# A change to a kernel

A Trainium2 kernel in Tile. Each change is traced through the code before it is run; then its result is given, and at the end why.

## The inputs

From the reference program:

~~~python
kernel_name = 'mk_xattn_seq_d2_seqx_r4_21ef65'
~~~

The reference program's inputs, by name, type and shape:

~~~text
x: float32 [4, 512, 320]
ctx_2048: float32 [4, 1024, 512]
fside_S_0: float32 [512]
L0_xattn_W_q: float32 [320, 320]
L0_xattn_W_k: float32 [512, 320]
L0_xattn_W_v: float32 [512, 320]
L0_xattn_W_k_ip: float32 [512, 320]
L0_xattn_W_v_ip: float32 [512, 320]
L0_xattn_W_out: float32 [320, 320]
L0_xattn_b_out: float32 [320]
L1_xattn_Wq: float32 [320, 320]
L1_xattn_Wk: float32 [320, 512]
L1_xattn_Wv: float32 [320, 512]
L1_xattn_Wk_ip: float32 [320, 512]
L1_xattn_Wv_ip: float32 [320, 512]
L1_xattn_Wo: float32 [320, 320]
L1_xattn_bo: float32 [320]
~~~

## The kernel

This version passes the check below. Parts that the changes do not touch are left out, as marked.

~~~python
from collections import deque
from contextlib import ExitStack
import numpy as np
import concourse.bacc as bacc
import concourse.bass as bass
import concourse.tile as tile
from concourse import mybir
from concourse._compat import with_exitstack
from concourse.bass_utils import run_bass_kernel_spmd
from concourse.masks import make_identity
F32 = mybir.dt.float32
AF = mybir.ActivationFunctionType
ALU = mybir.AluOpType
AX = mybir.AxisListType
PSUM = bass.MemoryType.PSUM
DRAM = bass.MemoryType.DRAM
P = 128
B, S, C = 4, 512, 320
T, E = 1024, 512
H, D = 20, 16
NIP = 4
NTXT0 = T - NIP
NTXT1 = 77
ST = S // P
TT = T // P
EC = E // P
CK = ((0, 128), (128, 128), (256, 64))
NC = len(CK)
HG = H // 4
TURNS = [(b, s) for b in range(B) for s in range(ST)]
NP = H // 2
NQ = ST * HG
QT = 256
V0W = D + NIP + 1
V1W = D + 1
V1P = H * V1W + 15
V1Q = 4 * V1W + 15
EH = E // 2
WIN = EH + V0W
TH = TT // 2
NEVER = -1e30
ZW = 32
ATTN_SCALE = 0.25
SEM_SCALE = 0.5
EPS2 = 1e-24
@with_exitstack
def xattn_pair(ctx_stack: ExitStack, tc: tile.TileContext, a: dict, out: bass.AP):
    nc = tc.nc
    def pool(name, bufs, **kw):
        return ctx_stack.enter_context(tc.tile_pool(name=name, bufs=bufs, **kw))
    cst = pool("cst", 1)
    big = pool("big", 1)
    wts = pool("wts", 2)
    ep = pool("ep", 8)
    e1p = pool("e1p", 6)
    st2 = pool("st2", 2)
    st3 = pool("st3", 3)
    dr = pool("dr", 3, space=DRAM)
    ps_sc = pool("ps_sc", 2, space=PSUM)
    ps_qs = pool("ps_qs", 1, space=PSUM)
    ps_tp = pool("ps_tp", 1, space=PSUM)
    def mm(out, lhsT, rhs, start, stop, on=False):
        tc.keep_in_program_order(nc.tensor.matmul(out, lhsT=lhsT, rhs=rhs, start=start, stop=stop, skip_group_check=on))
    def tr(out, in_, ident):
        tc.keep_in_program_order(nc.tensor.transpose(out, in_, ident))
    ending = [False]
    idle = [True]
    turn_of = [0]
    def tp(name):
        turn_of[0] += 1
        if idle[0] and turn_of[0] % 4:
            return ps_qs.tile([P, 512], F32, tag=f"qs{turn_of[0] % 4 - 1}", name=name)
        return ps_tp.tile([P, 512], F32, tag="tp", name=name)
    copies = [0]
    def evac(o, i):
        copies[0] += 1
        if copies[0] % 2:
            nc.vector.tensor_copy(o, i)
        else:
            nc.scalar.copy(o, i)
    ident = cst.tile([P, P], F32, name="ident")
    make_identity(nc, ident)
    kq = [cst.tile([P, T], F32, name=f"kq{l}") for l in range(2)]
    qq = [cst.tile([P, P], F32, name=f"qq{l}") for l in range(2)]
    zz = [cst.tile([P, ZW], F32, name=f"zz{l}") for l in range(2)]
    xv = {n: cst.tile([P, TH, V0W + EH + V0W], F32, name=f"xv_{n}") for n in ("11", "21", "t3", "t4")}
    xs = {n: cst.tile([P, TH, EH], F32, name=f"xs_{n}") for n in ("22", "t1", "t2")}
    own = cst.tile([H * NIP, H, D], F32, name="own")
    mask = cst.tile([P, TT + 1], F32, name="mask")
    last = cst.tile([P, 2], F32, name="last")
    drop = cst.tile([P, 1], F32, name="drop")
    wq = [cst.tile([P, NC, C], F32, name=f"wq{i}") for i in range(2)]
    wo0 = cst.tile([P, NC, C], F32, name="wo0")
    wo1 = cst.tile([P, NC, C], F32, name="wo1")
    bo = [cst.tile([P, C], F32, name=f"bo{i}") for i in range(2)]
    spat = cst.tile([P, ST], F32, name="spat")
    def load_chunks(t, name):
        for c, (c0, n) in enumerate(CK):
            nc.sync.dma_start(t[:n, c, :], a[name][c0 : c0 + n, :])
    def load_x(b, s, ns, pl, tag):
        t = pl.tile([P, ns, C], F32, tag=tag, name=f"{tag}_{b}_{s}")
        nc.sync.dma_start(t, a["x"][b, s * P : (s + ns) * P, :].rearrange("(t p) c -> p t c", p=P))
        return t
    recent = []
    def load_w(b, *names):
        for k, t in recent:
            if k == (b, names):
                return t
        t = wts.tile([P, EC, C + NIP], F32, tag="w", name=f"{'_'.join(names)}_{b}_{len(recent)}_{turn_of[0]}")
        for i, name in enumerate(names):
            src = a[name].rearrange("(n p) c -> p n c", p=P)
            if len(names) == 1:
                nc.sync.dma_start(t[:, :, 0:C], src)
            else:
                nc.sync.dma_start(t[:, :, i * 64 : i * 64 + 64], src[:, :, 2 * P : C])
        if names == ("L0_xattn_W_v",):
            nc.gpsimd.tensor_copy(t[:, :, C:], ipnT[:, :, b * NIP : (b + 1) * NIP])
        recent.append(((b, names), t))
        del recent[:-2]
        return t
    for w in (*wq, wo0, wo1):
        nc.vector.memset(w[64:, NC - 1, :], 0.0)
    load_chunks(wq[0], "L0_xattn_W_q")
    nc.scalar.dma_start(bo[0], a["L0_xattn_b_out"].partition_broadcast(P))
    for l in range(2):
        nc.vector.memset(zz[l], 0.0)
    nc.gpsimd.memset(last, 1.0)
    nc.gpsimd.memset(last[:, 1:2], -1.0)
    nc.gpsimd.affine_select(out=last, in_=last, compare_op=ALU.is_ge, fill=0.0, base=P - NIP - 1,
                            pattern=[[0, 2]], channel_multiplier=-1)
    nc.gpsimd.memset(drop, 0.0)
    nc.gpsimd.affine_select(out=drop, in_=drop, compare_op=ALU.is_ge, fill=NEVER, base=P - NIP - 1,
                            pattern=[[0, 1]], channel_multiplier=-1)
    for n in ("21", "t4"):
        nc.gpsimd.memset(xv[n], 0.0)
    nc.gpsimd.memset(xs["22"], 0.0)
    nc.gpsimd.memset(mask, 1.0)
    nc.gpsimd.affine_select(out=mask[:, 0:1], in_=mask[:, 0:1], compare_op=ALU.is_ge, fill=0.0, base=NTXT1 - 1,
                            pattern=[[0, 1]], channel_multiplier=-1)
    nc.gpsimd.affine_select(out=mask[:, 1:2], in_=mask[:, 1:2], compare_op=ALU.is_ge, fill=0.0, base=-NTXT1,
                            pattern=[[0, 1]], channel_multiplier=1)
    nc.gpsimd.memset(own, 1.0)
    nc.gpsimd.affine_select(out=own, in_=own, compare_op=ALU.is_ge, fill=0.0, base=0,
                            pattern=[[-NIP, H], [0, D]], channel_multiplier=1)
    nc.gpsimd.affine_select(out=own, in_=own, compare_op=ALU.is_ge, fill=0.0, base=NIP - 1,
                            pattern=[[NIP, H], [0, D]], channel_multiplier=-1)
    ipnT = cst.tile([P, EC, B * NIP], F32, name="ipnT")
    def normalised_ip():
        ipraw = st2.tile([B * NIP, E], F32, tag="pc", name="ipraw")
        for b in range(B):
            nc.scalar.dma_start(ipraw[b * NIP : (b + 1) * NIP, :], a["ctx_2048"][b, NTXT0:T, :])
        ipsq = st2.tile([B * NIP, E], F32, tag="pc", name="ipsq")
        ipn = cst.tile([B * NIP, 1], F32, name="ipn")
        nc.scalar.activation(ipsq, ipraw, AF.Square, accum_out=ipn)
        nc.vector.tensor_scalar(ipn, ipn, EPS2, None, ALU.max)
        ipl = cst.tile([B * NIP, 1], F32, name="ipl")
        nc.scalar.activation(ipl, ipn, AF.Sqrt)
        ipr = cst.tile([B * NIP, 1], F32, name="ipr")
        nc.vector.reciprocal(ipr, ipl)
        nc.vector.tensor_scalar(ipsq, ipraw, ipr, None, ALU.mult)
        pt = tp("pt_ipn")
        for e in range(EC):
            tr(pt[:, e * 16 : (e + 1) * 16], ipsq[:, e * P : (e + 1) * P], ident[:16, :16])
        nc.vector.tensor_copy(ipnT.rearrange("p e n -> p (e n)"), pt[:, 0 : EC * 16])
    class Batch:
        pass
    def zero_below(t):
        nc.gpsimd.memset(t[64:, NC - 1, :], 0.0)
        return t
    def transposed_x(src, ns, name, tag):
        n = ns * P
        t = zero_below(big.tile([P, NC, n], F32, tag=tag, name=name))
        def part(chunks):
            pt = tp(f"pt_{name}_{chunks[0]}")
            for k, c in enumerate(chunks):
                c0, m = CK[c]
                for j in range(ns):
                    tr(pt[:m, k * n + j * P : k * n + (j + 1) * P], src[:, j, c0 : c0 + m], ident)
            k = len([c for c in chunks if c < NC - 1])
            if k:
                evac(t[:, 0:k, :], pt[:, 0 : k * n].rearrange("p (c s) -> p c s", c=k))
            if NC - 1 in chunks:
                evac(t[:64, NC - 1, :], pt[:64, k * n : (k + 1) * n])
        return t, [lambda c=c: part(c) for c in (((0, 1), (2,)) if ns == 2 else ((0, 1, 2),))]
    def queries(t, ns, w, dst, name, tag):
        n = ns * P
        o = st2.tile([P, NC, n], F32, tag=tag, name=f"qs_{name}")
# ... lines 188 to 202 left out
    def projections(b):
        z = Batch()
        z.kd = [dr.tile([C, T], F32, tag=f"k{l}", name=f"kd{l}_{b}") for l in range(2)]
        z.v0d = dr.tile([P, TT, H * V0W], F32, tag="v0", name=f"v0d_{b}")
        z.v1d = dr.tile([P, TT + 1, V1P], F32, tag="v1", name=f"v1d_{b}")
        z.q0d = dr.tile([C, S], F32, tag="q0", name=f"q0d_{b}")
        z.q1d = {}
        z.td = [dr.tile([P, TH, EH], F32, tag=f"t{i}", name=f"td{i}_{b}") for i in range(4)]
        z.xr = {}
        steps = []
        def quarter(n):
            tiles = (n, n + TH)
            box = {}
            def buffer(tag, shape):
                pl = big if b else ep if tag == "raw" else e1p
                return pl.tile(shape, F32, tag=tag if b else {"raw": "e0", "cT": "e1"}[tag], name=f"{tag}_{b}_{n}")
            def load():
                box["raw"] = buffer("raw", [P, 2, E])
                for i, t in enumerate(tiles):
                    nc.sync.dma_start(box["raw"][:, i, :], a["ctx_2048"][b, t * P : (t + 1) * P, :])
                box["cT"] = buffer("cT", [P, EC, QT])
            def turn(half):
                if half == 0:
                    load()
                pt = tp(f"pt_cT_{b}_{n}_{half}")
                for e in range(2):
                    ee = 2 * half + e
                    for i in range(2):
                        tr(pt[:, e * QT + i * P : e * QT + (i + 1) * P], box["raw"][:, i, ee * P : (ee + 1) * P], ident)
                evac(box["cT"][:, 2 * half : 2 * half + 2, :].rearrange("p e t -> p (e t)"), pt)
            def sums():
                x = [[box["raw"][:, i, k * EH : (k + 1) * EH] for k in range(2)] for i in range(2)]
                t = [st2.tile([P, 2, EH], F32, tag="vst", name=f"sums{k}_{b}_{n}") for k in range(2)]
                (t1, t2), (t3, t4) = [(u[:, 0, :], u[:, 1, :]) for u in t]
                one, minus = (last[:, 0:1], last[:, 1:2]) if n == TH - 1 else (1.0, -1.0)
                nc.vector.tensor_tensor(t1, x[0][1], x[0][0], ALU.subtract)
                nc.vector.scalar_tensor_tensor(t2, x[1][1], one, t1, ALU.mult, ALU.subtract)
                nc.vector.scalar_tensor_tensor(t3, x[1][1], minus, x[0][1], ALU.mult, ALU.add)
                nc.vector.scalar_tensor_tensor(t4, x[1][0], one, t2, ALU.mult, ALU.subtract)
                for i in range(4):
                    nc.sync.dma_start(z.td[i][:, n, :], t[i // 2][:, i % 2, :])
            def key_parts(l):
                if l == 0:
                    m = QT if n < TH - 1 else QT - NIP
                    return (("L0_xattn_W_k", 0, m),) + ((("L0_xattn_W_k_ip", m, QT),) if m < QT else ())
                m = 0 if n else NTXT1
                return ((("L1_xattn_Wk", 0, m),) if m > 0 else ()) + (("L1_xattn_Wk_ip", m, QT),)
            def keys(l):
# ... lines 251 to 257 left out
                kst = st2.tile([P, 2, QT], F32, tag="kst", name=f"kst{l}_{b}_{n}")
# ... lines 259 to 262 left out
            def last_keys():
# ... lines 264 to 270 left out
                kst = st2.tile([P, QT], F32, tag="kst", name=f"kst_{b}_{n}")
# ... lines 272 to 276 left out
            def values0(i):
                t = tiles[i]
                w = load_w(b, "L0_xattn_W_v")
                pt = tp(f"pt_v0_{b}_{t}")
                for e in range(EC):
                    mm(pt[:, 0 : C + NIP], box["cT"][:, e, i * P : (i + 1) * P], w[:, e, :], e == 0, e == EC - 1)
                v = st2.tile([P, H, V0W], F32, tag="vst", name=f"v0_{b}_{t}")
                nc.gpsimd.memset(v[:, :, V0W - 1 : V0W], 1.0)
                nc.scalar.copy(v[:, :, 0:D], pt[:, 0:C].rearrange("p (h d) -> p h d", h=H))
                nc.vector.tensor_copy(v[:, :, D : D + NIP], pt[:, C : C + NIP].unsqueeze(1).to_broadcast([P, H, NIP]))
                nc.sync.dma_start(z.v0d[:, t, :], v.rearrange("p h w -> p (h w)"))
            def values1(t, src, w):
                pt = tp(f"pt_v1_{b}_{t}")
                for e in range(EC):
                    mm(pt[:, 0:C], src[:, e, :], w[:, e, 0:C], e == 0, e == EC - 1)
                v = st2.tile([P, V1P], F32, tag="vst", name=f"v1_{b}_{t}")
                heads = v[:, 0 : H * V1W].rearrange("p (h w) -> p h w", h=H)
                nc.gpsimd.memset(v[:, H * V1W : V1P], 0.0)
                nc.gpsimd.tensor_copy(heads[:, :, D], mask[:, t : t + 1].to_broadcast([P, H]))
                evac(heads[:, :, 0:D], pt[:, 0:C].rearrange("p (h d) -> p h d", h=H))
                nc.sync.dma_start(z.v1d[:, t, :], v)
            def values1_first(i):
                w = load_w(b, ("L1_xattn_Wv", "L1_xattn_Wv_ip")[i])
                m = big.tile([P, EC, P], F32, tag="raw", name=f"ctx_{b}_{i}")
                nc.gpsimd.memset(m, 0.0)
                lo, hi = ((0, NTXT1), (NTXT1, P))[i]
                nc.gpsimd.tensor_copy(m[:, :, lo:hi], box["cT"][:, :, lo:hi])
                values1(i, m, w)
            def values1_tile(i):
                t = tiles[i]
                values1(t + 1, box["cT"][:, :, i * P : (i + 1) * P], load_w(b, "L1_xattn_Wv_ip"))
            def values_ip():
                w = load_w(b, "L0_xattn_W_v_ip")
                z.vip = st2.tile([H * NIP, C], F32, tag="vip", name=f"vip_{b}")
                rep = big.tile([P, EC, H, NIP], F32, tag="xin", name=f"iprep_{b}")
                nc.gpsimd.tensor_copy(rep, box["cT"][:, :, QT - NIP : QT].unsqueeze(2).to_broadcast([P, EC, H, NIP]))
                pt = tp(f"pt_vip_{b}")
                for e in range(EC):
                    mm(pt[: H * NIP, 0:C], rep[:, e].rearrange("p h n -> p (h n)"), w[:, e, 0:C], e == 0, e == EC - 1)
                nc.vector.tensor_tensor(z.vip, pt[: H * NIP, 0:C], own.rearrange("p h d -> p (h d)"), ALU.mult)
            v1 = [lambda: values1_tile(0), lambda: values1_tile(1)]
            if n == 0:
                v1[0:1] = [lambda: values1_first(0), lambda: values1_first(1)]
            return [[lambda: turn(0), lambda: (turn(1), sums())], [lambda: keys(0)], [last_keys],
                    [lambda: values0(0), lambda: values0(1)], [values_ip] if n == 3 else [], [lambda: keys(1)], v1]
        def query_steps(s):
            hold = {}
            def first():
                t, hold["x"] = transposed_x(load_x(b, s, 2, big, "xin"), 2, f"xT0_{b}_{s}", "raw")
                hold["q"] = queries(t, 2, wq[0], z.q0d[:, s * P : (s + 2) * P], f"q0_{b}_{s}", "kst")
                hold["x"][0]()
            return [first, lambda: hold["x"][1](), lambda: hold["q"][0](), lambda: hold["q"][1]()]
        quarters = [quarter(n) for n in range(4)]
        q0 = query_steps(0) + query_steps(2)
        if b:
            return z, [f for kinds in quarters for kind in kinds for f in kind] + q0
        turns, keys0, last_k, v0, vip, keys1, v1 = [[f for kind in kinds for f in kind] for kinds in zip(*quarters)]
        return z, (turns, keys0 + last_k + q0, v0 + vip, keys1 + v1)
    G = [(turn, g) for turn in range(len(TURNS)) for g in range(HG)]
    stops = [0]
    late = deque()
    proj = deque()
    l1 = deque()
    wait_pv = deque()
    ew = deque()
    def load_quad(l, z, turn, g):
        s = TURNS[turn][1]
        q = z.q1d[turn] if l else z.q0d[:, s * P : (s + 1) * P]
        for r in range(4):
            c = 64 * g + D * r
            nc.sync.dma_start(qq[l][32 * r : 32 * r + D, :], q[c : c + D, :])
            nc.sync.dma_start(kq[l][32 * r : 32 * r + D, :], z.kd[l][c : c + D, :])
    def fill(l, c, m, name):
        pl, tag = (e1p, "e1") if l and not ending[0] else (ep, "e0")
        ps = [ps_sc.tile([P, 2, 512], F32, tag="sc", name=f"sc{name}_{c}_{i}") for i in range(2)]
        for j in range(TH):
            t = (TH * c + j) * P
            for r in range(4):
                mm(ps[r // 2][:, r % 2, j * P : (j + 1) * P], kq[l][32 * r : 32 * r + D, t : t + P],
                   qq[l][32 * r : 32 * r + D, :], True, True)
        lo, hi = (0, TH - c) if l == 0 else (1 - c, TH)
        e = []
        for i in range(2):
            e.append(pl.tile([P, 2, TH, P], F32, tag=tag, name=f"e{name}_{c}_{i}"))
            nc.scalar.copy(e[i].rearrange("p h t s -> p (h t s)"), ps[i].rearrange("p h n -> p (h n)"))
            nc.vector.tensor_reduce(m[:, c, 2 * i : 2 * i + 2, :],
                                    ps[i][:, :, lo * P : hi * P].rearrange("p h (t s) -> p h s t", s=P), AX.X, ALU.max)
        return e
    def spread(l, kinds, name):
        zt = st2.tile([P, ZW], F32, tag="zt", name=f"zt{name}")
        nc.vector.transpose(zt, zz[l])
        zd = dr.tile([4 * kinds, P], F32, tag=f"z{l}", name=f"zd{name}")
        for k in range(P // ZW):
            nc.sync.dma_start(zd[:, ZW * k : ZW * (k + 1)], zt[ZW * k : ZW * k + 4 * kinds, :])
        return zd
    def later(n, steps):
        ew.extend((stops[0] + n, f) for f in steps)
    def layer1(turn):
        b, s = TURNS[turn]
        z = zs[b]
        e1, ms, vq, box = {}, {}, {}, {}
        def name_of(g):
            return f"1_{turn}_{g}"
        def do_fill(g, c):
            if c and wait_pv and not ending[0]:
                while ew:
                    ew.popleft()[1]()
                wait_pv.popleft()[1]()
            if c == 0:
                ms[g] = big.tile([P, 2, 4, P], F32, tag="m1", name=f"m{name_of(g)}")
            e1[g, c] = fill(1, c, ms[g], name_of(g))
            if c == 0:
                vq[g] = st2.tile([P, TT + 1, V1Q], F32, tag="v1q", name=f"v1q_{turn}_{g}")
                nc.sync.dma_start(vq[g], z.v1d[:, :, g * 4 * V1W : g * 4 * V1W + V1Q])
            else:
                nc.vector.tensor_tensor(ms[g][:, 0], ms[g][:, 0], ms[g][:, 1], ALU.max)
                if g + 1 < HG:
                    load_quad(1, z, turn, g + 1)
        def do_max(g):
            m, name = ms.pop(g), name_of(g)
            ps = ps_sc.tile([P, 4, 2, P], F32, tag="sc", name=f"mx{name}")
            for h in range(4):
                tr(ps[:, h, 0, :], e1[g, 0][h // 2][:, h % 2, 0, :], ident)
                tr(ps[:, h, 1, :], m[:, 0, h, :], ident)
            of4 = ps.rearrange("p h k t -> p h (k t)")
            nc.vector.tensor_reduce(zz[1][:, 0:4], of4[:, :, NTXT1:], AX.X, ALU.max, negate=True)
            nc.vector.tensor_reduce(zz[1][:, 4:8], of4[:, :, 0:NTXT1], AX.X, ALU.max, negate=True)
            zd = spread(1, 2, name)
            bc = big.tile([P, 2, 4, P], F32, tag="bc1", name=f"bc{name}")
            ip, text = [zd[4 * k : 4 * k + 4, :] for k in range(2)]
            nc.sync.dma_start(bc[:, 1], ip.partition_broadcast(P))
            nc.sync.dma_start(bc[NTXT1:, 0], ip.partition_broadcast(P - NTXT1))
            nc.sync.dma_start(bc[0:NTXT1, 0], text.partition_broadcast(NTXT1))
            def do_exp(i, c):
                e = e1[g, c][i]
                own_bc = [bc[:, k, 2 * i : 2 * i + 2, :] for k in range(2)]
                eng = nc.gpsimd if i else nc.vector
                if c == 0:
                    nc.vector.tensor_tensor(e[:, :, 0, :], e[:, :, 0, :], own_bc[0], ALU.add)
                    eng.tensor_tensor(e[:, :, 1:, :], e[:, :, 1:, :], own_bc[1].unsqueeze(2).to_broadcast([P, 2, TH - 1, P]),
                                      ALU.add)
                else:
                    eng.tensor_tensor(e, e, own_bc[1].unsqueeze(2).to_broadcast([P, 2, TH, P]), ALU.add)
                flat = e.rearrange("p h t s -> p (h t s)")
                nc.scalar.activation(flat, flat, AF.Exp)
            later(1, [lambda i=i, c=c: do_exp(i, c) for c in range(2) for i in range(2)])
            wait_pv.append((stops[0] + 4, lambda: do_pv(g)))
        def do_pv(g):
            v, name = vq.pop(g), name_of(g)
            e = [e1.pop((g, c)) for c in range(2)]
            pv = tp(f"pv{name}")
            for r in range(4):
                mm(pv[32 * r : 32 * r + 32, P : 2 * P], v[:, 0, r * V1W : r * V1W + 32], e[0][r // 2][:, r % 2, 0, :],
                   True, True)
            for t in range(TT):
                for r in range(4):
                    mm(pv[32 * r : 32 * r + 32, 0:P], v[:, t + 1, r * V1W : r * V1W + 32],
                       e[t // TH][r // 2][:, r % 2, t % TH, :], t == 0, t == TT - 1)
            pc = st2.tile([P, 2 * P], F32, tag="pc", name=f"pc{name}")
            nc.scalar.copy(pc, pv[:, 0 : 2 * P])
            late.append(lambda: normalise(g, pc))
        def normalise(g, pc):
            if "oT" not in box:
                box["oT"] = zero_below(big.tile([P, NC, P], F32, tag="oT1", name=f"oT1_{turn}"))
            oT, name = box["oT"], name_of(g)
            d = big.tile([P, 2 * P], F32, tag="den", name=f"den{name}")
            nc.vector.stream_shuffle(d, pc, [D] * 32)
            nc.vector.reciprocal(d, d)
            nc.gpsimd.tensor_tensor(d, pc, d, ALU.mult)
            o = big.tile([P, P], F32, tag="oq", name=f"oq{name}")
            nc.gpsimd.tensor_tensor(o, d[:, 0:P], d[:, P:], ALU.add)
            for r in range(4):
                lo = 64 * (g % 2) + D * r
                nc.sync.dma_start(oT[lo : lo + D, g // 2, :], o[32 * r : 32 * r + D, :])
            if g == HG - 1:
                late.extend([lambda: None] * 2 + [lambda: project(oT)])
        def project(oT):
            pt = tp(f"pt_y1_{turn}")
            for c in range(NC):
                mm(pt[:, 0:C], oT[:, c, :], wo1[:, c, :], c == 0, c == NC - 1)
            y = big.tile([P, C], F32, tag="y", name=f"y1_{turn}")
            nc.vector.tensor_tensor(y, pt[:, 0:C], z.xr[turn][:, 0, :], ALU.add)
            nc.sync.dma_start(out[b, s * P : (s + 1) * P, :], y)
        z.q1d[turn] = dr.tile([C, P], F32, tag="q1", name=f"q1d_{turn}")
        t, (x_part,) = transposed_x(z.xr[turn], 1, f"xT1_{turn}", "xT1")
        (q_part,) = queries(t, 1, wq[1], z.q1d[turn], f"q1_{turn}", "qst")
        def second():
            q_part()
            zx = z.xr[turn][:, 0, :]
            nc.gpsimd.tensor_tensor(zx, zx, bo[1], ALU.add)
        def start():
            l1.append((lambda: load_quad(1, z, turn, 0), True))
            for g in range(HG):
                l1.extend([(lambda g=g: do_fill(g, 0), False), (lambda g=g: do_fill(g, 1), False),
                           (lambda g=g: do_max(g), False)])
            l1_free()
        late.extend([x_part, second, start])
    def l1_free():
        while l1 and l1[0][1]:
            l1.popleft()[0]()
    def l1_step():
        if l1:
            l1.popleft()[0]()
            l1_free()
    def values_step():
        if wait_pv and wait_pv[0][0] <= stops[0]:
            wait_pv.popleft()[1]()
    zs = {}
    es, ms, state = {}, {}, {}
    def of(turn):
        if turn not in state:
            state[turn] = {
                "pv": st2.tile([P, H, V0W], F32, tag="pv", name=f"pv0_{turn}"),
                "ss": st2.tile([P, H, 2], F32, tag="ss", name=f"ss0_{turn}"),
                "ips": st2.tile([P, H, NIP], F32, tag="ips", name=f"ips0_{turn}"),
            }
        return state[turn]
    def fill0(gi, c):
        if gi >= len(G):
            return
        name = f"0_{gi}"
        if c == 0:
            ms[gi] = big.tile([P, 2, 4, P], F32, tag="m0", name=f"m{name}")
        e = fill(0, c, ms[gi], name)
        for i in range(2):
            es[gi, i, c] = e[i]
        if c:
            m = ms[gi]
            nc.vector.tensor_tensor(m[:, 0], m[:, 0], m[:, 1], ALU.max)
            for i in range(2):
                x = m[:, 0, 2 * i : 2 * i + 2, :]
                nc.vector.scalar_tensor_tensor(x, x, drop[:, 0:1], e[i][:, :, TH - 1, :], ALU.add, ALU.max)
            if gi + 1 < len(G):
                turn, g = G[gi + 1]
                load_quad(0, zs[TURNS[turn][0]], turn, g)
    def max0(gi):
        if gi >= len(G):
            return
        turn, g = G[gi]
        name, m = f"0_{gi}", ms.pop(gi)
        pt = tp(f"mx{name}").rearrange("p (h t) -> p h t", h=4)
        for h in range(4):
            tr(pt[:, h, :], m[:, 0, h, :], ident)
        nc.vector.tensor_reduce(zz[0][:, 0:4], pt[:, :, 0 : P - NIP], AX.X, ALU.max, negate=True)
        nc.vector.tensor_copy(of(turn)["ips"][:, 4 * g : 4 * g + 4, :], pt[:, :, P - NIP :])
        zd = spread(0, 1, name)
        bc = big.tile([P, 4, P], F32, tag="bc0", name=f"bc{name}")
        nc.sync.dma_start(bc, zd.partition_broadcast(P))
        def do_exp(i, c):
            e, mine = es[gi, i, c], bc[:, 2 * i : 2 * i + 2, :]
            if c == 0:
                nc.vector.tensor_tensor(e, e, mine.unsqueeze(2).to_broadcast([P, 2, TH, P]), ALU.add)
            else:
                nc.vector.scalar_tensor_tensor(e[:, :, TH - 1, :], e[:, :, TH - 1, :], drop[:, 0:1], mine, ALU.add, ALU.add)
                nc.gpsimd.tensor_tensor(e[:, :, 0 : TH - 1, :], e[:, :, 0 : TH - 1, :],
                                        mine.unsqueeze(2).to_broadcast([P, 2, TH - 1, P]), ALU.add)
            flat = e.rearrange("p h t s -> p (h t s)")
            nc.scalar.activation(flat, flat, AF.Exp)
            if c == 0:
                nc.gpsimd.tensor_tensor(e[:, 1], e[:, 1], e[:, 0], ALU.subtract)
        later(1, [lambda i=i, c=c: do_exp(i, c) for i in range(2) for c in range(2)])
    WINDOWS = {"11": (0, V0W + WIN), "21": (V0W, V0W + WIN), "t3": (0, WIN), "t4": (0, WIN)}
    def load_block(n, b):
        src = a["ctx_2048"][b].rearrange("(t p) e -> p t e", p=P)
        if n in ("t1", "t2", "t3", "t4"):
            t = xv[n][:, :, V0W : V0W + EH] if n in xv else xs[n]
            nc.sync.dma_start(t, zs[b].td[int(n[1]) - 1])
            return
        t = xv[n][:, :, V0W : V0W + EH] if n in xv else xs[n]
        i, k = int(n[0]) - 1, int(n[1]) - 1
        src = src[:, i * TH : (i + 1) * TH, k * EH : (k + 1) * EH]
        if i:
            nc.sync.dma_start(t[:, 0 : TH - 1, :], src[:, 0 : TH - 1, :])
            nc.sync.dma_start(t[: P - NIP, TH - 1, :], src[: P - NIP, TH - 1, :])
        else:
            nc.sync.dma_start(t, src)
    def window(gi, i, n):
        if gi < len(G):
            turn, g = G[gi]
            b, t0 = TURNS[turn][0], 0 if n in ("11", "t3") else TH
            for k in {"11": (0, 1), "21": (0,)}.get(n, (1,)):
                h, lo = 4 * g + 2 * i + k, 0 if k else V0W + EH
                nc.sync.dma_start(xv[n][:, :, lo : lo + V0W], zs[b].v0d[:, t0 : t0 + TH, h * V0W : (h + 1) * V0W])
    class Unit:
        def __init__(self, gi, i):
            self.gi, self.i, self.name = gi, i, f"{gi}_{i}"
            turn, g = G[gi]
            self.b, self.w, self.h = TURNS[turn][0], of(turn), 4 * g + 2 * i
            self.next = (gi + i, 1 - i)
            self.final = i == 1 and gi + 1 < len(G) and TURNS[G[gi + 1][0]][0] != self.b
            self.bank = [f"qs{(2 * gi + i + k) % 3}" for k in range(3)]
            self.v1, self.c1, self.v2, self.c2 = slice(0, V0W), slice(V0W, WIN), slice(EH, WIN), slice(0, EH)
        def e(self, block):
            return es[self.gi, self.i, int(block[1]) - 1][:, int(block[0]) - 1]
        def psum(self, k):
            return ps_qs.tile([P, 512], F32, tag=self.bank[k], name=f"b{k}_{self.name}")
# ... lines 573 to 585 left out
        def sum2(self):
            self.s2 = st2.tile([P, TH, P], F32, tag="s2", name=f"s2_{self.name}")
            nc.gpsimd.tensor_tensor(self.s2, self.e("21"), self.e("22"), ALU.add)
        def square(self, x, r, k):
            junk = big.tile([P, EH], F32, tag="junk", name=f"junk{r}{k}_{self.name}")
            nc.scalar.activation(junk, x, AF.Square, accum_out=self.w["ss"][:, self.h + r, k : k + 1])
        def add_square(self, x, y, r, k):
            c = st2.tile([P, EH], F32, tag="c", name=f"c{r}{k}_{self.name}")
            nc.vector.tensor_tensor(c, x, y, ALU.add)
            self.square(c, r, k)
        def values(self, r):
            return self.w["pv"][:, self.h + r, :]
        def part0(self):
            self.b1, self.b2 = self.psum(0), self.psum(1)
            self.product(self.b1, "11", "11", True)
            p1 = big.tile([P, WIN], F32, tag="p1", name=f"p1_{self.name}")
            nc.scalar.copy(p1, self.b1[:, V0W : V0W + WIN])
            nc.gpsimd.tensor_tensor(self.e("11"), self.e("11"), self.s2, ALU.add)
            self.product(self.b2, "12", "21", True)
            nc.gpsimd.tensor_tensor(self.e("12"), self.e("12"), self.s2, ALU.subtract)
            self.add_square(self.b2[:, self.c2], p1[:, self.c2], 0, 0)
            nc.vector.tensor_tensor(self.values(0), self.b2[:, self.v2], p1[:, self.v2], ALU.add)
        def part1(self):
            self.b3 = self.psum(2)[:, 0:EH]
            self.product(self.b3, "11", "t1", True)
            self.p5 = big.tile([P, EH], F32, tag="p5", name=f"p5_{self.name}")
            nc.vector.tensor_copy(self.p5, self.b3)
            self.product(self.b1[:, self.c1], "s2", "t2", False)
            self.u = big.tile([P, EH], F32, tag="u", name=f"u_{self.name}")
            nc.scalar.copy(self.u, self.b1[:, self.c1])
        def part2(self):
            self.product(self.b3, "12", "22", False)
            self.add_square(self.b3, self.u, 0, 1)
            self.product(self.b1, "21", "t3", False)
            self.add_square(self.b1[:, self.c1], self.p5, 1, 1)
        def part3(self):
            self.product(self.b1, "22", "t4", False)
            self.square(self.b1[:, self.c1], 1, 0)
            nc.vector.tensor_copy(self.values(1), self.b1[:, self.v1])
    def finish(turn):
        b, s = TURNS[turn]
        w, z, name = state.pop(turn), zs[b], f"0_{turn}"
        def small(tag, shape):
            return (st2 if tag in ("pT", "oT") else big).tile(shape, F32, tag=tag, name=f"{tag}_{name}")
        def wide(t, n=NIP):
            return t.unsqueeze(2).to_broadcast([P, H, n])
        z.xr[turn] = xr = load_x(b, s, 1, st3, "xr")
# ... lines 633 to 652 left out
        mx = small("mx", [P, H])
# ... lines 654 to 662 left out
        of2, box = o.rearrange("p h d -> p (h d)"), {}
        def turn_ip():
            pt = tp(f"pt_p_{name}")
            tr(pt[: H * NIP, 0:P], pe.rearrange("p h n -> p (h n)"), ident)
            box["pT"] = small("pT", [H * NIP, P])
            nc.vector.tensor_copy(box["pT"], pt[: H * NIP, 0:P])
        def add_ip():
            pt = tp(f"pt_ip_{name}")
            mm(pt[:, 0:C], box["pT"], z.vip, True, True)
            nc.vector.tensor_tensor(of2, pt[:, 0:C], of2, ALU.add)
        def turn_out():
            pt = tp(f"pt_o_{name}")
            for c, (c0, n) in enumerate(CK):
                tr(pt[:n, c * P : (c + 1) * P], of2[:, c0 : c0 + n], ident)
            box["oT"] = zero_below(small("oT", [P, NC, P]))
            nc.vector.tensor_copy(box["oT"][:, 0:2].rearrange("p c s -> p (c s)"), pt[:, 0 : 2 * P])
            nc.vector.tensor_copy(box["oT"][:64, 2, :], pt[:64, 2 * P : 3 * P])
        def multiply():
            pt = tp(f"pt_y_{name}")
            for c in range(NC):
                mm(pt[:, 0:C], box["oT"][:, c, :], wo0[:, c, :], c == 0, c == NC - 1)
            nc.vector.tensor_tensor(xr[:, 0, :], pt[:, 0:C], xr[:, 0, :], ALU.add)
            layer1(turn)
        late.extend([lambda: None] * 2 + [turn_ip, add_ip, turn_out, multiply])
    z, (turns, scores, layer0, rest) = projections(0)
    zs[0] = z
# ... lines 689 to 691 left out
    for f in scores:
        f()
    load_quad(0, z, 0, 0)
    for f in layer0[:4]:
        f()
    load_chunks(wo0, "L0_xattn_W_out")
    load_chunks(wq[1], "L1_xattn_Wq")
    load_chunks(wo1, "L1_xattn_Wo")
    nc.sync.dma_start(bo[1], a["L1_xattn_bo"].partition_broadcast(P))
    nc.sync.dma_start(spat, a["fside_S_0"].rearrange("(t p) -> p t", p=P))
    fill0(0, 0)
    for f in layer0[4:6]:
# ... lines 704 to 710 left out
    for n in xv:
        window(0, 0, n)
    proj.extend(rest)
    while ew:
        ew.popleft()[1]()
    idle[0] = False
    def end_stop():
        stops[0] += 1
        for _ in range(2):
            if ew and ew[0][0] <= stops[0]:
                ew.popleft()[1]()
    def item():
        for q in (late, proj):
            if q:
                q.popleft()()
                break
    def stop(gi, k):
        item()
        if k == 3:
            max0(gi + 1)
        if k < 2:
            fill0(gi + 1, k)
        if k in ((0, 1, 3, 4, 5, 7) if ending[0] else (4, 5, 7)):
            l1_step()
        if k in (4, 6) or ending[0]:
            values_step()
        end_stop()
    units = {}
    def ahead(gi, i):
        if gi < len(G):
            units[gi, i] = Unit(gi, i)
            units[gi, i].sum2()
    ahead(0, 0)
    for gi, (turn, g) in enumerate(G):
        b, s = TURNS[turn]
        n = gi % NQ
        ending[0] = gi == len(G) - 1
        if n == 1 and b + 1 < B:
            zs[b + 1], steps = projections(b + 1)
            proj.extend(steps)
        if n == NQ - 2:
            while proj:
                proj.popleft()()
        for i in range(2):
            u = units.pop((gi, i))
            for k, part in enumerate((u.part0, u.part1, u.part2, u.part3)):
                part()
                stop(gi, 4 * i + k)
                if k == 2:
                    ahead(gi + i, 1 - i)
            for c in range(2):
                es.pop((gi, i, c))
        if g == HG - 1:
            finish(turn)
    idle[0] = True
    while late or l1 or wait_pv:
        if late:
            late.popleft()()
        l1_step()
        values_step()
        end_stop()
_INS = [
    "x", "ctx_2048", "fside_S_0",
    "L0_xattn_W_q", "L0_xattn_W_k", "L0_xattn_W_v", "L0_xattn_W_k_ip", "L0_xattn_W_v_ip", "L0_xattn_W_out",
    "L0_xattn_b_out",
    "L1_xattn_Wq", "L1_xattn_Wk", "L1_xattn_Wv", "L1_xattn_Wk_ip", "L1_xattn_Wv_ip", "L1_xattn_Wo", "L1_xattn_bo",
]
def kernel(**inputs):
    nc = bacc.Bacc("TRN2", target_bir_lowering=False, num_devices=1)
    arrays, aps = {}, {}
    for name in _INS:
# ... lines 782 to 786 left out
        aps[name] = nc.dram_tensor(f"in_{name}_dram", v.shape, mybir.dt.from_np(v.dtype), kind="ExternalInput").ap()
    out = nc.dram_tensor("out_dram", (B, S, C), F32, kind="ExternalOutput").ap()
    with tile.TileContext(nc) as tc:
        xattn_pair(tc, aps, out)
    r = run_bass_kernel_spmd(nc, [arrays], core_ids=[0])
    return r.results[0]["out_dram"]
~~~

## The check

Each version is built for the chip and then run in the instruction-level simulator with its race detector on. The run must end, and the outputs must be finite and agree with the reference within bounds. A version can fail by a data race, a semaphore race, a deadlock, NaN or inf, wrong values, a read of memory that it has not written, or a refusal by the build. The simulator fills memory that was never written with NaN and refuses most reads of bytes that still belong to an earlier tile. Tile gives a tile its slot at its first write; tiles of one tag take their slots in the order in which the code first writes them, while other ready work may be reordered; a deadlock over slots is found when the kernel is built.

## Change 1, to the kernel above

~~~diff
--- before.py
+++ after.py
@@ -28,6 +28,7 @@
 NC = len(CK)
 HG = H // 4
 TURNS = [(b, s) for b in range(B) for s in range(ST)]
+R_TXT, R_IP, R_ALL, KR = 16, 17, 18, 19
 NP = H // 2
 NQ = ST * HG
 QT = 256
@@ -80,9 +81,10 @@
             nc.scalar.copy(o, i)
     ident = cst.tile([P, P], F32, name="ident")
     make_identity(nc, ident)
-    kq = [cst.tile([P, T], F32, name=f"kq{l}") for l in range(2)]
-    qq = [cst.tile([P, P], F32, name=f"qq{l}") for l in range(2)]
-    zz = [cst.tile([P, ZW], F32, name=f"zz{l}") for l in range(2)]
+    kq = [[cst.tile([P, T], F32, name=f"kq{l}_{i}") for i in range(1 + l)] for l in range(2)]
+    qq = [[cst.tile([P, P], F32, name=f"qq{l}_{i}") for i in range(1 + l)] for l in range(2)]
+    nmz = [cst.tile([P, P], F32, name=f"nmz_{i}") for i in range(2)]
+    zz = cst.tile([P, ZW], F32, name="zz")
     xv = {n: cst.tile([P, TH, V0W + EH + V0W], F32, name=f"xv_{n}") for n in ("11", "21", "t3", "t4")}
     xs = {n: cst.tile([P, TH, EH], F32, name=f"xs_{n}") for n in ("22", "t1", "t2")}
     own = cst.tile([H * NIP, H, D], F32, name="own")
@@ -122,8 +124,17 @@
         nc.vector.memset(w[64:, NC - 1, :], 0.0)
     load_chunks(wq[0], "L0_xattn_W_q")
     nc.scalar.dma_start(bo[0], a["L0_xattn_b_out"].partition_broadcast(P))
-    for l in range(2):
-        nc.vector.memset(zz[l], 0.0)
+    nc.vector.memset(zz, 0.0)
+    for i in range(2):
+        nc.vector.memset(qq[1][i], 0.0)
+        nc.vector.memset(nmz[i], 0.0)
+    nc.gpsimd.memset(kq[1][0], 1.0)
+    for r in range(4):
+        rows = kq[1][0][32 * r : 32 * r + 32, :]
+        for row, lo, hi in ((R_IP, 0, NTXT1), (R_TXT, NTXT1, T)):
+            nc.gpsimd.affine_select(out=rows[:, lo:hi], in_=rows[:, lo:hi], compare_op=ALU.not_equal, fill=0.0,
+                                    base=-row, pattern=[[0, hi - lo]], channel_multiplier=1)
+    nc.vector.tensor_copy(kq[1][1], kq[1][0])
     nc.gpsimd.memset(last, 1.0)
     nc.gpsimd.memset(last[:, 1:2], -1.0)
     nc.gpsimd.affine_select(out=last, in_=last, compare_op=ALU.is_ge, fill=0.0, base=P - NIP - 1,
@@ -337,93 +348,75 @@
     late = deque()
     proj = deque()
     l1 = deque()
-    wait_pv = deque()
+    sub = deque()
     ew = deque()
     def load_quad(l, z, turn, g):
         s = TURNS[turn][1]
         q = z.q1d[turn] if l else z.q0d[:, s * P : (s + 1) * P]
+        k = buffer(l, turn, g)
         for r in range(4):
             c = 64 * g + D * r
-            nc.sync.dma_start(qq[l][32 * r : 32 * r + D, :], q[c : c + D, :])
-            nc.sync.dma_start(kq[l][32 * r : 32 * r + D, :], z.kd[l][c : c + D, :])
-    def fill(l, c, m, name):
-        pl, tag = (e1p, "e1") if l and not ending[0] else (ep, "e0")
+            nc.sync.dma_start(qq[l][k][32 * r : 32 * r + D, :], q[c : c + D, :])
+            nc.sync.dma_start(kq[l][k][32 * r : 32 * r + D, :], z.kd[l][c : c + D, :])
+    def buffer(l, turn, g):
+        return (turn * HG + g) % 2 if l else 0
+    def fill(c, m, name):
         ps = [ps_sc.tile([P, 2, 512], F32, tag="sc", name=f"sc{name}_{c}_{i}") for i in range(2)]
         for j in range(TH):
             t = (TH * c + j) * P
             for r in range(4):
-                mm(ps[r // 2][:, r % 2, j * P : (j + 1) * P], kq[l][32 * r : 32 * r + D, t : t + P],
-                   qq[l][32 * r : 32 * r + D, :], True, True)
-        lo, hi = (0, TH - c) if l == 0 else (1 - c, TH)
+                mm(ps[r // 2][:, r % 2, j * P : (j + 1) * P], kq[0][0][32 * r : 32 * r + D, t : t + P],
+                   qq[0][0][32 * r : 32 * r + D, :], True, True)
         e = []
         for i in range(2):
-            e.append(pl.tile([P, 2, TH, P], F32, tag=tag, name=f"e{name}_{c}_{i}"))
+            e.append(ep.tile([P, 2, TH, P], F32, tag="e0", name=f"e{name}_{c}_{i}"))
             nc.scalar.copy(e[i].rearrange("p h t s -> p (h t s)"), ps[i].rearrange("p h n -> p (h n)"))
             nc.vector.tensor_reduce(m[:, c, 2 * i : 2 * i + 2, :],
-                                    ps[i][:, :, lo * P : hi * P].rearrange("p h (t s) -> p h s t", s=P), AX.X, ALU.max)
+                                    ps[i][:, :, 0 : (TH - c) * P].rearrange("p h (t s) -> p h s t", s=P), AX.X, ALU.max)
         return e
-    def spread(l, kinds, name):
-        zt = st2.tile([P, ZW], F32, tag="zt", name=f"zt{name}")
-        nc.vector.transpose(zt, zz[l])
-        zd = dr.tile([4 * kinds, P], F32, tag=f"z{l}", name=f"zd{name}")
-        for k in range(P // ZW):
-            nc.sync.dma_start(zd[:, ZW * k : ZW * (k + 1)], zt[ZW * k : ZW * k + 4 * kinds, :])
-        return zd
     def later(n, steps):
         ew.extend((stops[0] + n, f) for f in steps)
     def layer1(turn):
         b, s = TURNS[turn]
         z = zs[b]
-        e1, ms, vq, box = {}, {}, {}, {}
+        e1, ms, qas, vq, box = {}, {}, {}, {}, {}
         def name_of(g):
             return f"1_{turn}_{g}"
-        def do_fill(g, c):
-            if c and wait_pv and not ending[0]:
-                while ew:
-                    ew.popleft()[1]()
-                wait_pv.popleft()[1]()
-            if c == 0:
-                ms[g] = big.tile([P, 2, 4, P], F32, tag="m1", name=f"m{name_of(g)}")
-            e1[g, c] = fill(1, c, ms[g], name_of(g))
-            if c == 0:
-                vq[g] = st2.tile([P, TT + 1, V1Q], F32, tag="v1q", name=f"v1q_{turn}_{g}")
-                nc.sync.dma_start(vq[g], z.v1d[:, :, g * 4 * V1W : g * 4 * V1W + V1Q])
-            else:
-                nc.vector.tensor_tensor(ms[g][:, 0], ms[g][:, 0], ms[g][:, 1], ALU.max)
-                if g + 1 < HG:
-                    load_quad(1, z, turn, g + 1)
-        def do_max(g):
-            m, name = ms.pop(g), name_of(g)
-            ps = ps_sc.tile([P, 4, 2, P], F32, tag="sc", name=f"mx{name}")
-            for h in range(4):
-                tr(ps[:, h, 0, :], e1[g, 0][h // 2][:, h % 2, 0, :], ident)
-                tr(ps[:, h, 1, :], m[:, 0, h, :], ident)
-            of4 = ps.rearrange("p h k t -> p h (k t)")
-            nc.vector.tensor_reduce(zz[1][:, 0:4], of4[:, :, NTXT1:], AX.X, ALU.max, negate=True)
-            nc.vector.tensor_reduce(zz[1][:, 4:8], of4[:, :, 0:NTXT1], AX.X, ALU.max, negate=True)
-            zd = spread(1, 2, name)
-            bc = big.tile([P, 2, 4, P], F32, tag="bc1", name=f"bc{name}")
-            ip, text = [zd[4 * k : 4 * k + 4, :] for k in range(2)]
-            nc.sync.dma_start(bc[:, 1], ip.partition_broadcast(P))
-            nc.sync.dma_start(bc[NTXT1:, 0], ip.partition_broadcast(P - NTXT1))
-            nc.sync.dma_start(bc[0:NTXT1, 0], text.partition_broadcast(NTXT1))
-            def do_exp(i, c):
-                e = e1[g, c][i]
-                own_bc = [bc[:, k, 2 * i : 2 * i + 2, :] for k in range(2)]
-                eng = nc.gpsimd if i else nc.vector
-                if c == 0:
-                    nc.vector.tensor_tensor(e[:, :, 0, :], e[:, :, 0, :], own_bc[0], ALU.add)
-                    eng.tensor_tensor(e[:, :, 1:, :], e[:, :, 1:, :], own_bc[1].unsqueeze(2).to_broadcast([P, 2, TH - 1, P]),
-                                      ALU.add)
-                else:
-                    eng.tensor_tensor(e, e, own_bc[1].unsqueeze(2).to_broadcast([P, 2, TH, P]), ALU.add)
-                flat = e.rearrange("p h t s -> p (h t s)")
-                nc.scalar.activation(flat, flat, AF.Exp)
-            later(1, [lambda i=i, c=c: do_exp(i, c) for c in range(2) for i in range(2)])
-            wait_pv.append((stops[0] + 4, lambda: do_pv(g)))
+        def do_max(g, i, half):
+            if g not in ms:
+                ms[g] = st2.tile([P, 2, 4], F32, tag="m1", name=f"m{name_of(g)}")
+            k, m = buffer(1, turn, g), ms[g][:, :, 2 * i : 2 * i + 2]
+            ps = ps_sc.tile([P, 2, 512], F32, tag="sc", name=f"mx{name_of(g)}_{i}_{half}")
+            for j in range(2):
+                r = 32 * (2 * i + j)
+                mm(ps[:, j, :], qq[1][k][r : r + D, :], kq[1][k][r : r + D, half * 512 : half * 512 + 512], True, True)
+            def rows(row):
+                return nmz[k].rearrange("p (r n) -> p r n", r=4)[:, 2 * i : 2 * i + 2, row]
+            if half == 0:
+                nc.vector.tensor_reduce(rows(R_TXT), ps[:, :, 0:NTXT1], AX.X, ALU.max, negate=True)
+            nc.vector.tensor_reduce(m[:, half, :], ps[:, :, 0 if half else NTXT1 : 512], AX.X, ALU.max, negate=True)
+            if half:
+                nc.vector.tensor_tensor(rows(R_IP), m[:, 0, :], m[:, 1, :], ALU.min)
+        def do_sub(g):
+            k = buffer(1, turn, g)
+            pt = tp(f"pt_nm{name_of(g)}")
+            tr(pt[:, 0:P], nmz[k], ident)
+            qas[g] = st2.tile([P, P], F32, tag="qa", name=f"qa{name_of(g)}")
+            nc.vector.tensor_tensor(qas[g], pt[:, 0:P], qq[1][k], ALU.add)
+        def do_exp(g, i, half):
+            k, name = buffer(1, turn, g), f"{name_of(g)}_{i}_{half}"
+            ps = ps_sc.tile([P, 2, 512], F32, tag="sc", name=f"ex{name}")
+            for j in range(TH):
+                t = (TH * half + j) * P
+                for h in range(2):
+                    r = 32 * (2 * i + h)
+                    mm(ps[:, h, j * P : (j + 1) * P], kq[1][k][r : r + KR, t : t + P], qas[g][r : r + KR, :], True, True)
+            e = e1p.tile([P, 2, TH, P], F32, tag="e1", name=f"e{name}")
+            nc.scalar.activation(e.rearrange("p i j s -> p (i j s)"), ps.rearrange("p i n -> p (i n)"), AF.Exp)
+            e1[g, i, half] = e
         def do_pv(g):
             v, name = vq.pop(g), name_of(g)
-            e = [e1.pop((g, c)) for c in range(2)]
+            e = [[e1.pop((g, i, half)) for i in range(2)] for half in range(2)]
             pv = tp(f"pv{name}")
             for r in range(4):
                 mm(pv[32 * r : 32 * r + 32, P : 2 * P], v[:, 0, r * V1W : r * V1W + 32], e[0][r // 2][:, r % 2, 0, :],
@@ -464,23 +457,41 @@
             q_part()
             zx = z.xr[turn][:, 0, :]
             nc.gpsimd.tensor_tensor(zx, zx, bo[1], ALU.add)
+        def values(g):
+            if g < HG:
+                vq[g] = st2.tile([P, TT + 1, V1Q], F32, tag="v1q", name=f"v1q_{turn}_{g}")
+                nc.sync.dma_start(vq[g], z.v1d[:, :, g * 4 * V1W : g * 4 * V1W + V1Q])
+        def first_loads():
+            load_quad(1, z, turn, 0)
+            load_quad(1, z, turn, 1)
+            values(0)
+        def first_maxima(half):
+            x = (turn * HG) % 2
+            do_max(0, x, half)
+            do_max(0, 1 - x, half)
+            if half:
+                sub.append(lambda: 0 in qas or do_sub(0))
+        def step(g, k):
+            x, half = (k + turn * HG + g) % 2, k // 2
+            if g + 1 < HG:
+                do_max(g + 1, 1 - x, half)
+            if g not in qas:
+                do_sub(g)
+            do_exp(g, x, half)
+            if k == 0 and g:
+                do_pv(g - 1)
+            if k == 1:
+                values(g + 1)
+            if k == 3 and g + 2 < HG:
+                load_quad(1, z, turn, g + 2)
+            if k == 3 and g + 1 < HG:
+                sub.append(lambda: g + 1 in qas or do_sub(g + 1))
         def start():
-            l1.append((lambda: load_quad(1, z, turn, 0), True))
-            for g in range(HG):
-                l1.extend([(lambda g=g: do_fill(g, 0), False), (lambda g=g: do_fill(g, 1), False),
-                           (lambda g=g: do_max(g), False)])
-            l1_free()
+            l1.append(first_loads)
+            l1.extend(lambda half=half: first_maxima(half) for half in range(2))
+            l1.extend(lambda g=g, k=k: step(g, k) for g in range(HG) for k in range(4))
+            l1.append(lambda: do_pv(HG - 1))
         late.extend([x_part, second, start])
-    def l1_free():
-        while l1 and l1[0][1]:
-            l1.popleft()[0]()
-    def l1_step():
-        if l1:
-            l1.popleft()[0]()
-            l1_free()
-    def values_step():
-        if wait_pv and wait_pv[0][0] <= stops[0]:
-            wait_pv.popleft()[1]()
     zs = {}
     es, ms, state = {}, {}, {}
     def of(turn):
@@ -497,7 +508,7 @@
         name = f"0_{gi}"
         if c == 0:
             ms[gi] = big.tile([P, 2, 4, P], F32, tag="m0", name=f"m{name}")
-        e = fill(0, c, ms[gi], name)
+        e = fill(c, ms[gi], name)
         for i in range(2):
             es[gi, i, c] = e[i]
         if c:
@@ -517,9 +528,13 @@
         pt = tp(f"mx{name}").rearrange("p (h t) -> p h t", h=4)
         for h in range(4):
             tr(pt[:, h, :], m[:, 0, h, :], ident)
-        nc.vector.tensor_reduce(zz[0][:, 0:4], pt[:, :, 0 : P - NIP], AX.X, ALU.max, negate=True)
+        nc.vector.tensor_reduce(zz[:, 0:4], pt[:, :, 0 : P - NIP], AX.X, ALU.max, negate=True)
         nc.vector.tensor_copy(of(turn)["ips"][:, 4 * g : 4 * g + 4, :], pt[:, :, P - NIP :])
-        zd = spread(0, 1, name)
+        zt = st2.tile([P, ZW], F32, tag="zt", name=f"zt{name}")
+        nc.vector.transpose(zt, zz)
+        zd = dr.tile([4, P], F32, tag="zd", name=f"zd{name}")
+        for k in range(P // ZW):
+            nc.sync.dma_start(zd[:, ZW * k : ZW * (k + 1)], zt[ZW * k : ZW * k + 4, :])
         bc = big.tile([P, 4, P], F32, tag="bc0", name=f"bc{name}")
         nc.sync.dma_start(bc, zd.partition_broadcast(P))
         def do_exp(i, c):
@@ -720,7 +735,7 @@
             if ew and ew[0][0] <= stops[0]:
                 ew.popleft()[1]()
     def item():
-        for q in (late, proj):
+        for q in (sub, late, proj):
             if q:
                 q.popleft()()
                 break
@@ -730,10 +745,8 @@
             max0(gi + 1)
         if k < 2:
             fill0(gi + 1, k)
-        if k in ((0, 1, 3, 4, 5, 7) if ending[0] else (4, 5, 7)):
-            l1_step()
-        if k in (4, 6) or ending[0]:
-            values_step()
+        if l1 and k in ((0, 1, 2, 4, 5, 6) if ending[0] else (2, 4, 5, 6)):
+            l1.popleft()()
         end_stop()
     units = {}
     def ahead(gi, i):
@@ -763,12 +776,10 @@
         if g == HG - 1:
             finish(turn)
     idle[0] = True
-    while late or l1 or wait_pv:
-        if late:
-            late.popleft()()
-        l1_step()
-        values_step()
-        end_stop()
+    while sub or late or l1:
+        if l1:
+            l1.popleft()()
+        item()
 _INS = [
     "x", "ctx_2048", "fside_S_0",
     "L0_xattn_W_q", "L0_xattn_W_k", "L0_xattn_W_v", "L0_xattn_W_k_ip", "L0_xattn_W_v_ip", "L0_xattn_W_out",
~~~

### Trace

1. The diff in order.
 - Constants `R_TXT, R_IP, R_ALL, KR = 16, 17, 18, 19`.
 - `kq`, `qq`: one buffer for layer 0, two for layer 1. New `nmz` pair; a single `zz`.
 - Setup: `qq[1]`, `nmz` zeroed; `kq[1][0]` set to ones, rows 16 and 17 masked, then copied to `kq[1][1]`.
 - `wait_pv` goes, `sub` comes; `load_quad` picks a buffer by parity; `fill` serves layer 0 only; `spread` is inlined with DRAM tag `zd`.
 - Layer 1: `do_fill` gone; `do_max`, `do_sub`, `do_exp` are new; tag `m1` moves to `st2`, tag `qa` is new, tag `bc1` is gone.
 - The `l1` queue gets `first_loads`, two `first_maxima`, twenty `step`s and a `do_pv`.
 - `item` serves `sub` first; `stop` pops `l1` at k in (2, 4, 5, 6); the tail loop is rewritten.

2. Space. SBUF adds `kq` 4096, `qq` 512, `nmz` 1024, `qa` 1024 and a small `m1`; it drops `m1` 4096, `bc1` 4096 and a `zz`. The total shrinks. PSUM stays at ps_sc 2x2 banks, qs0..2 and tp: eight.

3. Are rows 16 to 18 written before the K=19 matmul reads them? `memset(kq[1][0], 1.0)` covers everything, and `load_quad` rewrites only `32 * r : 32 * r + D`, rows 0..15. In `base=-row`, not_equal fills 0 where the slice row equals `row`: row 17 is 0 for t < 77, row 16 is 0 from 77 on. This takes the channel index relative to the slice, which the Trainium skill does not say. `qas` rows 16 and 17 are the negated maxima and row 18 is 0, so R_ALL adds nothing. The algebra holds under that reading.

4. Matmul legality. `do_max` writes `ps[:, j, :]`, 512 fp32, one bank; j=0 and j=1 use different row tiles but different banks. `do_exp` does likewise with `ps[:, h, ...]`. Row-tile sharing of a bank, which the Trainium skill's PSUM page warns of, does not arise inside one tile. `do_sub` has one PSUM and one SBUF input, legal on Vector.

5. Double buffers. Turn 0: g=0 uses buffer 0, g=1 buffer 1. `step(0,3)` calls `load_quad(...,2)` into buffer 0 after the last `do_exp(0)` and after `do_sub(0)`. `step(1,0)` writes `nmz[0]` for g=2, after `do_sub(0)` read it. Turn 1, g=0 has (5+0)%2 = 1, while turn 0's g=4 had 0. Nothing is overwritten early in code order, and Tile orders those accesses.

6. `e1` slots: at `step(g,0)`, four tiles of g-1 plus one of g are live, then `do_pv(g - 1)` releases four. That is 5 of 6. For batch 0, four `cT` tiles sit there until `rest` ends; `rest` is 4 keys plus 9 values, 13 items at up to 8 per gi, done well before layer 1 begins at gi 6. `v1q`: `values(g+1)` at k=1 follows `do_pv(g-1)` at k=0, so two slots suffice.

7. Does the `l1` queue keep up? Per turn it receives 1 + 2 + 5*4 + 1 = 24 items. One turn of layer 0 spans HG = 5 values of gi, each with four pops at k = 2, 4, 5, 6, so 20 pops. The old form had 15 paid items against 15 pops. So the queue falls behind by four items per turn, and a turn of layer 1 takes six gi instead of five.

8. Running it by hand. `finish(0)` comes after gi 4 and queues `None, None, turn_ip, add_ip, turn_out, multiply`; `layer1` adds `x_part, second, start`. At one item per stop, `start` runs about gi 6, k=0. Turn 0's 24 items take gi 6..11, and `do_pv(4)` is at gi 11, k=6. Turn 1's start comes at about gi 11, so the queue stays essentially busy. `do_pv(4)` of turn t is near gi 6t + 11, never materially earlier. Its `normalise`, two empty items and `project` follow, near gi 6t + 12. Middle trip t=6: project near gi 48, while `finish(9)` is after gi 49. Still in order.

9. Who depends on that lag? `z.xr[turn]` comes from `load_x(b, s, 1, st3, "xr")` with `st3 = pool("st3", 3)`. Its last read is in `project`: `nc.vector.tensor_tensor(y, pt[:, 0:C], z.xr[turn][:, 0, :], ALU.add)`. So `xr` of turn t+3 needs the slot of turn t. For t=11, `do_pv(4)` is near gi 6*11+11 = 77 and `project` near gi 78. `finish(14)` is after gi 74, and `multiply` of turn 14 is in gi 75 or so, about two gi before. A few stops of `sub` or `normalise` work ahead in `item` do not close that gap. The crossing starts near t=9: `project(9)` about gi 66, `multiply(12)` about gi 65.

10. Could reordering rescue it? `multiply` of turn 14 does `pt = tp(...)`, matmuls, then `nc.vector.tensor_tensor(xr[:, 0, :], pt[:, 0:C], xr[:, 0, :], ALU.add)`. With `idle[0] = False`, `tp` always returns `ps_tp`'s one slot. That add waits for the load of `xr_14`, which waits for the release of `xr_11`, which waits for `project(11)`. `project(11)` needs a `tp` tile that is first written after `multiply(14)`'s in code order, and that slot is released only by the waiting add. Its matmuls are also held by `keep_in_program_order`. The cycle closes on every schedule. Hidden lines of `finish` can only add uses of `xr`; they do not remove this one.

11. A second tile to look at: `q1d_{turn}` in `dr`, a DRAM pool. `load_quad` reads it up to `step(2,3)` of its turn, 15 items in, near gi 6t + 9, while `q1d` of t+3 is written near gi 5t + 21. The `xr` cycle stands without it.

12. The tail: `while sub or late or l1` drains everything, and a stale `sub` closure is harmless by `g + 1 in qas or`. `ew` is not drained there, but layer 1 no longer uses it, and layer 0's entries are consumed at two per stop.

13. Weighing. The channel-index reading in step 3 would give wrong values only if the run got that far. The slot cycle over `xr` and `tp` comes from 24 items against 20 pops per turn and is independent of the schedule. The build would be expected to find it while allocating slots, so the forecast is a deadlock.

Verdict before the run: it deadlocks (chance of passing: 7 in 100).

### Result

The version deadlocked.

~~~text
DeadlockException: Deadlock detected!
Tile oT1_10_24775 (needed by I-24776, InstMemset from kernel.py::179) is waiting for a slot of tag 'oT1' of pool 'big' (bufs=1); all of that tag's slots are held by oT1_9_22775.
Tile xr_3_0_23796 (needed by I-23797, InstDMACopy from kernel.py::104) is waiting for a slot of tag 'xr' of pool 'st3' (bufs=3); all of that tag's slots are held by xr_2_1_18657, xr_2_2_20360, xr_2_3_22090.
Tile xT1_13_25741 (needed by I-25742, InstMemset from kernel.py::179) is waiting for a slot of tag 'xT1' of pool 'big' (bufs=1); all of that tag's slots are held by xT1_12_24055.
Tile v1q_10_1_24573 (needed by I-24574, InstDMACopy from kernel.py::463) is waiting for a slot of tag 'v1q' of pool 'st2' (bufs=2); all of that tag's slots are held by v1q_10_0_24294, v1q_9_4_23595.
Tile oT_0_15_28980 (needed by I-28981, InstMemset from kernel.py::179) is waiting for a slot of tag 'oT' of pool 'st2' (bufs=2); all of that tag's slots are held by oT_0_13_25696, oT_0_14_27356.
If the tiles on a line above must be live at the same time, raise bufs= for their tag or give some of them another tag.
  line 800, in kernel: with tile.TileContext(nc) as tc:
~~~

## Trying a fix

Steps 7 to 10 found it. The message's `xr_3_0` is turn 12, waiting in `st3` (bufs=3) while `xr_2_1`, turn 9, is still held, the crossing step 9 names. The five-gi turn needs at least 24 pops; four of eight stops give 20.

~~~diff
--- before.py
+++ after.py
@@ -746,5 +746,5 @@
         if k < 2:
             fill0(gi + 1, k)
-        if l1 and k in ((0, 1, 2, 4, 5, 6) if ending[0] else (2, 4, 5, 6)):
+        if l1 and k in ((0, 1, 2, 4, 5, 6, 7) if ending[0] else (2, 4, 5, 6, 7)):
             l1.popleft()()
         end_stop()
~~~

A fifth pop at k=7 gives 25 per turn against 24 items, so the lag stops growing: `project(t)` falls near gi 5t + 12, well before `finish(t + 3)` after gi 5t + 19. No tile is added, and the order inside `l1` stays, so `e1` still peaks at five of six. The spare is one pop. The channel index of step 3 and numeric agreement, untested by the failed build, remain the main risks. Chance of passing: 84 in 100.

The patched version passed the check.

The run confirms that 25 pops against 24 items remove the slot deadlock and that the outputs agree with the reference; the patched version was not run on a chip. The patch cures the rate and leaves the order inside `l1` unchanged. It gives up the pacing of four stops per gi, since the stop at k=7 now carries layer 1 work too. The added 7 in the `ending[0]` tuple was not tested alone.

## Why change 1 failed

Tile frees a slot only after the tile's last use, and tiles of the one-slot tag `tp` take that slot in code order. A `project` issued after the `multiply` of the turn three later needs a `tp` slot that the add in that `multiply` must release. The add waits for the load of `xr`, and the load waits for the slot that only `project` frees. `keep_in_program_order` also holds the matmuls of `project` behind the transposes of `x_part` where these are issued first, and those transposes read the same waiting `xr` tile. Before the change the same three slots sufficed: 15 paid items met 15 pops, and `do_pv` was kept apart in `wait_pv`.

The trace in hindsight. The forecast was right. Steps 7 to 10 decide it, and step 9 even placed the start "near t=9".

Step 9 is loose in one number: "about two gi before" for turns 11 and 14. Its own counts, 78 for `project` and 75 for `multiply`, give three.

Step 10 rightly did not need the left-out lines of `finish`: the load, the add in `multiply` and the read in `project` that close the cycle are all printed. Step 3's doubt about the channel index could not be tested by the failing build, which gave no program. The patched version keeps those setup lines and passes. The rate of 25 pops to 24 items takes away the growing lag.

To carry over. When a change alters the items queued per turn or the pops per turn, compare the two counts, and follow any growing lag to the last turn against every tile that a delayed step must free, such as the three `xr` slots here.
